# A change to a kernel

A Trainium2 kernel in raw Bass. Each change is traced through the code before it is run; then its result is given, and at the end why.

## The inputs

From the reference program:

~~~python
kernel_name = 'mk_conv_attn_hybrid_d2_conv_nchw512_r2_15d6fb'
~~~

The reference program's inputs, by name, type and shape:

~~~text
x: float32 [4, 256, 32, 32]
L0_conv_Wq: float32 [32, 256]
L0_conv_bq: float32 [32]
L0_conv_Wk: float32 [32, 256]
L0_conv_bk: float32 [32]
L0_conv_Wv: float32 [256, 256]
L0_conv_bv: float32 [256]
L0_conv_alpha: float32 [1]
L1_attn_proxy: float32 [16, 256]
L1_ffn_gate_w: float32 [8, 256]
L1_ffn_w1: float32 [8, 256, 1024]
L1_ffn_b1: float32 [8, 1024]
L1_ffn_w2: float32 [8, 1024, 256]
L1_ffn_b2: float32 [8, 256]
~~~

## The kernel

This version passes the check below. Parts that the changes do not touch are left out, as marked.

~~~python
from contextlib import ExitStack
import concourse.bass as bass
from concourse import mybir
from concourse.alu_op_type import AluOpType as ALU
F32 = mybir.dt.float32
F32R = mybir.dt.float32r
BF16 = mybir.dt.bfloat16
I32 = mybir.dt.int32
U32 = mybir.dt.uint32
ACT = mybir.ActivationFunctionType
AX = mybir.AxisListType
P = 128
B, C, N = 4, 256, 1024
KT = C // P
IT = N // P
NT = B * IT
TOK = B * N
MID = 32
HALF = 512
NP = 16
# ... lines 21 to 28 stand in the diff
LN_EPS = 1e-5
# ... lines 30 to 35 stand in the diff
def mm3(eng, out, lhs, rhs, first, last):
    (lh, ll), (rh, rl) = lhs, rhs
    eng.matmul(out, ll, rh, start=first, stop=False)
    eng.matmul(out, lh, rl, start=False, stop=False)
    return eng.matmul(out, lh, rh, start=False, stop=last)
class Fixed:
    def __init__(self, keep):
        self.proxy, self.gate = keep("proxy", [P, KT, NP]), keep("gate", [P, KT, E])
        self.causal = keep("causal", [P, P])
        self.before = keep("before", [P, P], BF16)
# ... lines 46 to 51 left out
        self.tile_id = keep("tile_id", [P, TILES])
class Norm:
    def __init__(self, keep, sem, name, fixed):
# ... lines 55 to 57 left out
        self.stat_d, self.mv_d, self.var_d, self.std_d, self.shift_d, self.done = (
            sem(name + "_" + n) for n in ("stats", "mean_var", "var", "inv_std", "shift", "applied"))
# ... lines 60 to 68 left out
    def scale_and_shift(self, pool, c):
# ... lines 70 to 73 left out
        pool.tensor_tensor(inv_std, self.mv[:, :, 1], self.fixed.eps[:, :], ALU.add).then_inc(self.var_d, 1)
# ... lines 75 to 77 left out
        pool.tensor_tensor(shift, shift, inv_std, ALU.mult).then_inc(self.shift_d, 1)
# ... lines 79 to 86 left out
def build(nc, x_ch, x_tok, wqk3, bqk3, wv_t, bv, alpha, proxy_t, gate_t, w1, b1_t, w2, b2, out):
    wsplit = nc.dram_tensor("wsplit", [E, P, WROW], F32, kind="Internal").ap()
    normed = nc.dram_tensor("normed", [TOK + P, C], F32, kind="Internal").ap()
    places = nc.dram_tensor("places", [SLOTS, 2], I32, kind="Internal").ap()
    with ExitStack() as outer:
        def sem(name):
            return outer.enter_context(nc.semaphore(name))
# ... lines 94 to 96 left out
        wbuf = keep("wbuf", [P, 2, WROW], F32R)
        ident = keep("ident", [P, P])
# ... lines 99 to 101 left out
        norm1 = Norm(keep, sem, "norm1", fixed)
        record_out = [sem(f"record_out{par}") for par in range(2)]
        stage_a(nc, sem, tok, wbuf, ident, fixed, xraw, xn, norm1, record_out, wsplit, normed, places, proxy_t, gate_t,
                x_ch, x_tok, wqk3, bqk3, wv_t, bv, alpha, w1, w2)
        tabs = keep("tabs", [P, 6, TILES], I32)
        bias1, bias2 = keep("bias1", [P, E, FT]), keep("bias2", [P, E, C])
        stage_b(nc, sem, tok, ident, fixed, xn, norm1, record_out, tabs, bias1, bias2, normed, places, b1_t, b2, out)
        stage_c(nc, sem, wbuf, ident, tabs, bias1, bias2, wsplit, normed, places, out)
def stage_a(nc, sem, tok, wbuf, ident, fixed, xraw, xn, norm1, record_out, wsplit, normed, places, proxy_t, gate_t,
            x_ch, x_tok, wqk3, bqk3, wv_t, bv, alpha, w1, w2):
    with ExitStack() as ctx:
        def sb(name, shape, dt=F32):
            return ctx.enter_context(nc.sbuf_tensor(name, shape, dt))
# ... lines 115 to 134 left out
        wqk_in, consts, x_in, tok_in = sem("a_wqk_in"), sem("a_consts"), sem("a_x_in"), sem("a_tok_in")
        ident0, ident_ok, wsm_hi, wsm_ok = sem("a_ident0"), sem("a_ident"), sem("a_wsm_hi"), sem("a_wsm")
        x_hi, x_split = sem("a_x_hi"), sem("a_x_split")
        qk_mm, qk_full, qk_hi, qk_ok = sem("a_qk_mm"), sem("a_qk_full"), sem("a_qk_hi"), sem("a_qk_ok")
        v_mm, v_full, v_hi, v_ok = sem("a_v_mm"), sem("a_v_full"), sem("a_v_hi"), sem("a_v_ok")
        scored, maxed, exped = sem("a_scored"), sem("a_maxed"), sem("a_exped")
        turned, pt_hi, pt_ok = sem("a_turned"), sem("a_pt_hi"), sem("a_pt_ok")
        recip, scaled = sem("a_recip"), sem("a_scaled")
        summed, added = sem("a_summed"), sem("a_added")
        set0, norm_set, padding_ok = sem("a_set0"), sem("a_norm_set"), sem("a_padding")
        routing_in = sem("a_routing_in")
        w_in, w_hi, w_lo = [sem("a_w1_in"), sem("a_w2_in")], sem("a_w_hi"), sem("a_w_lo")
        w_out = [[sem(f"a_w{part + 1}_out{par}") for part in range(2)] for par in range(2)]
# ... lines 148 to 153 left out
        def _(sp):
# ... lines 155 to 158 left out
            sp.dma_start(bvb[:, 0, :], bv.partition_broadcast(P)).then_inc(consts, 16)
            sp.dma_start(alb[:, :], alpha.partition_broadcast(P)).then_inc(consts, 16)
            sp.wait_ge(x_in, 16)
            sp.wait_ge(consts, 64)
            sp.dma_start(tok[:, :, :], x_tok.rearrange("(g p) c -> p g c", p=P)).then_inc(tok_in, 16)
            sp.dma_start(fixed.proxy[:, :, :], proxy_t.rearrange("(k p) n -> p k n", p=P)).then_inc(routing_in, 16)
            sp.dma_start(fixed.gate[:, :, :], gate_t.rearrange("(k p) n -> p k n", p=P)).then_inc(routing_in, 16)
            def load(e, part):
                src = (w1, w2)[part][bass.ds(e, 1)].rearrange("a (k p) f -> p (a k) f", p=P)
                dst = wraw[:, part].rearrange("p (k f) -> p k f", k=(KT, FT)[part])
                sp.dma_start(dst, src).then_inc(w_in[part], 16)
            def store(i, par, part):
                at = slice(part * W2AT, (part + 1) * W2AT)
                sp.dma_start(wsplit[bass.ds(i + 2, 1)].rearrange("a p w -> (a p) w")[:, at],
                             wbuf[:, par, at].bitcast(F32)).then_inc(w_out[par][part], 16)
            load(2, 0)
            load(2, 1)
            with sp.Fori(0, E // 2 - 1) as h:
                for par in range(2):
                    for part in range(2):
                        wait_apart(sp, w_lo, done((h * 2 + par) * 2 + part))
                        load((h * 2 + (par + 3)) % E, part)
                        store(h * 2 + par, par, part)
            for part in range(2):
                wait_apart(sp, w_lo, done((E - 2) * 2 + part))
                load(1, part)
            for s in w_out[0] + w_out[1]:
                sp.wait_ge(s, 16 * (E // 2))
            sp.wait_ge(routing_in, 32)
        @block.gpsimd
        def _(pool):
            pool.sem_inc(w_lo, CREDIT)
            for s in (v_ok, norm1.var_d, norm1.std_d, norm1.shift_d):
                pool.sem_inc(s, CREDIT)
            for s in w_out[0] + w_out[1]:
                pool.sem_inc(s, 16)
            pool.memset(ident[:, :], 0.0).then_inc(ident0, 1)
            pool.wait_ge(ident0, 1)
            pool.affine_select(out=ident[:, :], in_=ident[:, :], compare_op=ALU.not_equal, fill=1.0,
                               base=0, pattern=[[-1, P]], channel_multiplier=1).then_inc(ident_ok, 1)
            pool.memset(fixed.causal[:, :], 1.0).then_inc(set0, 1)
            pool.memset(fixed.before[:, :], 1.0).then_inc(set0, 1)
# ... lines 201 to 206 left out
            pool.iota(fixed.tile_id[:, :], pattern=[[1, TILES]], base=0, channel_multiplier=0,
# ... lines 208 to 224 left out
            pool.dma_start(normed[TOK:TOK + P, :], zero_row[:, :]).then_inc(record_out[1], 16)
            def image(b, more):
                for ch in range(4):
                    pool.wait_ge(v_hi, done(b * 4 + ch))
                    pool.tensor_tensor(vl[:, 2 * ch:2 * ch + 2, :], vf[:, ch % 2].rearrange("p (j c) -> p j c", j=2),
                                       vh[:, 2 * ch:2 * ch + 2, :].bitcast(F32), ALU.subtract).then_inc(v_ok, 1)
                for par in range(2):
                    for part in range(2):
                        if more and (par, part) == (0, 1):
                            pool.wait_ge(x_hi, b + 3)
                            pool.tensor_tensor(xl[:, :, :], xraw[:, :, :], xh[:, :, :].bitcast(F32),
                                               ALU.subtract).then_inc(x_split, 1)
                        pool.wait_ge(w_hi, (b * 4 + (par * 2 + part + 1)) * 2)
                        at, n = part * W2AT, W2AT // 2
                        pool.tensor_tensor(wbuf[:, par, at + n:at + 2 * n], wraw[:, part],
                                           wbuf[:, par, at:at + n].bitcast(F32), ALU.subtract).then_inc(w_lo, 1)
# ... lines 241 to 247 left out
        def _(act):
            for s in (exped, pt_hi, qk_full, v_hi, norm1.done):
                act.sem_inc(s, CREDIT)
            def load_x(b):
                act.dma_start(xraw[:, :, :], x_ch[bass.ds(b, 1)].rearrange("a (k p) n -> p (a k) n", p=P)
                              ).then_inc(x_in, 16)
            def whole_qk(b, kind):
                act.wait_ge(qk_mm, done(b * 2 + kind))
                act.wait_ge(turned, done(b * IT - 2 + kind))
                act.activation(qkf[:, kind], (ps_sc, ps_pt[0])[kind][0:3 * MID, :], ACT.Identity,
                               bias=bqk[:, kind:kind + 1]).then_inc(qk_full, 1)
            def image(b, more):
                def high_v(ch):
# ... lines 261 to 263 left out
                    act.activation(vh[:, 2 * ch:2 * ch + 2, :], vf[:, ch % 2], ACT.Copy).then_inc(v_hi, 1)
# ... lines 265 to 270 left out
                def hi_tile(it):
                    act.wait_ge(turned, done(b * IT + it))
                    act.wait_ge(summed, done(b * IT + it - 2))
                    act.activation(pth[:, it % 2], ps_pt[it % 2].rearrange("p (j i) -> p j i", j=IT),
                                   ACT.Copy).then_inc(pt_hi, 1)
                def weights_high(it):
                    par, part, half = it // 4, it // 2 % 2, it % 2
                    if half == 0:
                        act.wait_ge(w_in[part], (b * 2 + (par + 1)) * 16)
                        act.wait_ge(w_out[par][part], (b + 1) * 16)
                    at, n = part * W2AT, W2AT // 4
                    act.activation(wbuf[:, par, at + half * n:at + (half + 1) * n], wraw[:, part, half * n:(half + 1) * n],
                                   ACT.Copy).then_inc(w_hi, 1)
# ... lines 284 to 290 left out
                for it in range(IT):
# ... lines 292 to 299 left out
                    if it == IT - 2 and not more:
                        act.wait_ge(x_in, 16 * (B + 1))
                        norm1.apply(act, chunk_tiles(tok, 0), xn[:, 0], 0)
                    if it == 2 and more:
                        act.wait_ge(x_in, (b + 2) * 16)
                        act.wait_ge(v_mm, done(b * 4 + 3))
                        act.activation(xh[:, :, :], xraw[:, :, :], ACT.Copy).then_inc(x_hi, 1)
# ... lines 307 to 312 left out
            act.wait_ge(x_in, 16)
            for k in range(KT):
                act.activation(xh[:, k], xraw[:, k], ACT.Copy).then_inc(x_hi, 1)
# ... lines 316 to 322 left out
        def _(dve):
            for s in (norm1.stat_d, norm1.mv_d, qk_ok, v_full, maxed, pt_ok, scaled, recip, added, qk_hi):
                dve.sem_inc(s, CREDIT)
# ... lines 326 to 328 left out
            dve.tensor_tensor(wql[:, :, :, :], wq_raw[:, :, :, :], wqh[:, :, :, :].bitcast(F32), ALU.subtract).then_inc(wsm_ok, 1)
            for k in range(KT):
                dve.wait_ge(x_hi, k + 1)
                dve.tensor_tensor(xl[:, k], xraw[:, k], xh[:, k].bitcast(F32), ALU.subtract).then_inc(x_split, 1)
# ... lines 333 to 336 left out
            def stack(b, kind):
# ... lines 338 to 341 left out
                at = slice(MID, 2 * MID) if kind == 0 else slice(2 * MID, 3 * MID)
# ... lines 343 to 394 left out
        def _(pe):
# ... lines 396 to 399 left out
            def project_qk(b, kind):
# ... lines 401 to 406 left out
                for n in range(N // HALF):
                    cols = slice(n * HALF, (n + 1) * HALF)
# ... lines 409 to 412 left out
            def image(b, more):
                pe.wait_ge(pt_ok, done(b * IT - 1))
                def project_v(ch):
# ... lines 416 to 418 left out
                    for j in range(2):
                        rows = slice((2 * ch + j) * P, (2 * ch + j + 1) * P)
# ... lines 421 to 424 left out
                def score(it):
# ... lines 426 to 429 left out
                    for n in range(N // HALF):
                        cols = slice(n * HALF, (n + 1) * HALF)
# ... lines 432 to 470 left out
def stage_b(nc, sem, tok, ident, fixed, xn, norm1, record_out, tabs, bias1, bias2, normed, places, b1_t, b2, out):
    with ExitStack() as ctx:
        def sb(name, shape, dt=F32):
            return ctx.enter_context(nc.sbuf_tensor(name, shape, dt))
        def ps(name, shape):
            return ctx.enter_context(nc.psum_tensor(name, shape, F32))
# ... lines 477 to 499 left out
        count_i, tiles_i = sb("count_i", [P, E], I32), sb("tiles_i", [P, E], I32)
        n_tiles, ends = sb("n_tiles", [P, E]), sb("ends", [P, E])
        past, picked = sb("past", [P, TILES, E]), sb("picked", [P, TILES, E])
        passed, starts, first = sb("passed", [P, TILES]), sb("starts", [P, TILES]), sb("first", [P, TILES])
        expert, expert_i = sb("expert", [P, TILES]), sb("expert_i", [P, TILES], I32)
# ... lines 505 to 512 left out
        ps_count = ps_small[:, 0:E]
# ... lines 514 to 531 left out
        def steps(eng, body):
            for i in range(-2, 1):
                body(i, i % 2)
            with eng.Fori(0, CH // 2 - 2) as k:
                for j in range(2):
                    body(k * 2 + (1 + j), 1 - j)
            for i in range(CH - 3, CH + 1):
                body(i, i % 2)
# ... lines 540 to 543 left out
        def _(sp):
# ... lines 545 to 547 left out
            def body(i, par):
# ... lines 549 to 561 left out
        def _(pool):
            for s in (norm2.var_d, norm2.std_d, norm2.shift_d):
                pool.sem_inc(s, CREDIT)
            def scatter(c, par):
                wait_apart(pool, record_d, done(c))
                for k, b in [(k, b) for k in range(2) for b in range(B)]:
                    pool.indirect_dma_start(
                        out=places, out_offset=bass.IndirectOffsetOnAxis(ap=place[:, par, k, b:b + 1], axis=0),
                        in_=record[:, par, k, b, :], in_offset=None).then_inc(record_out[par], 16)
            def body(i, par):
# ... lines 572 to 584 left out
        def _(act):
# ... lines 586 to 595 left out
            def body(i, par):
# ... lines 597 to 609 left out
                if exists(far):
                    act.wait_ge(prel_d, done(far))
                    act.activation(prod_rel[:, :, :], prod_rel[:, :, :], ACT.Exp, scale=float(NP) ** -0.5).then_inc(pexp_d, 1)
# ... lines 613 to 616 left out
                if exists(far):
                    act.wait_ge(pw_mm, done(far))
                    act.wait_ge(out_mm, done(far - 2))
                    act.activation(turned_pw[:, par], ps_pw[0:NP, :].rearrange("p (b t) -> p b t", b=2 * B),
                                   ACT.Copy).then_inc(pw_turned_d, 1)
            steps(act, body)
        @block.vector
        def _(dve):
            for s in (norm2.stat_d, norm2.mv_d, prod_d, pmax_d, prel_d, psum_d, prec_d, pw_d, attn_d, tok_d, state_d,
                      logit_d, top_d, topid_d, topf_d, hot_d, chose_d, newly_d, count_d, rank_d,
                      hotrank_d, placef_d, place_d, gap_d, den_d, share_d, record_d, tokid_d):
                dve.sem_inc(s, CREDIT)
            def wide(small):
                return small.unsqueeze(2).to_broadcast([P, B, NP])
            def proxy_softmax_in(c, par):
# ... lines 632 to 637 left out
                dve.tensor_tensor(prod_rel[:, :, :], prod[:, par], wide(prod_max[:, :]), ALU.subtract).then_inc(prel_d, 1)
            def proxy_softmax_out(c):
                dve.wait_ge(pexp_d, done(c))
                dve.tensor_reduce(prod_sum[:, :], prod_rel[:, :, :], AX.X, ALU.add).then_inc(psum_d, 1)
# ... lines 642 to 645 left out
                dve.tensor_tensor(prod_w[:, :, :], prod_rel[:, :, :], wide(prod_sum[:, :]), ALU.mult).then_inc(pw_d, 1)
            def mask(c):
                dve.wait_ge(a_mm, done(c))
                dve.tensor_tensor(attn[:, :, :], ps_a[:, :].rearrange("p (b t) -> p b t", b=B),
                                  fixed.causal[:, :].unsqueeze(1).to_broadcast([P, B, P]), ALU.mult).then_inc(attn_d, 1)
            def grow_state(c, par):
                dve.wait_ge(state_mm, done(c))
                dve.wait_ge(out_mm, done(c - 1))
                dve.tensor_tensor(state[:, 1 - par], ps_pw[0:NP, :].rearrange("p (b d) -> p b d", b=B), state[:, par],
                                  ALU.add).then_inc(state_d, 1)
            def add_out(c):
                dve.wait_ge(out_mm, done(c))
                dve.tensor_tensor(chunk_tiles(tok, c), ps_out[:, :].rearrange("p (b d) -> p b d", b=B), chunk_tiles(tok, c),
                                  ALU.add).then_inc(tok_d, 1)
            def choose(c):
# ... lines 661 to 667 left out
                dve.tensor_tensor(gap[:, :], top[:, :, 1], top[:, :, 0], ALU.subtract).then_inc(gap_d, 1)
# ... lines 669 to 671 left out
            def mark(c):
# ... lines 673 to 675 left out
                for k in range(2):
                    last = dve.tensor_tensor(hot[:, k], fixed.expert_id[:, :].unsqueeze(1).to_broadcast([P, B, E]),
# ... lines 678 to 682 left out
                dve.tensor_tensor(chose[:, :, :], hot[:, 0], hot[:, 1], ALU.add).then_inc(chose_d, 1)
            def find_places(c, par):
                dve.wait_ge(rank_mm, done(c))
                dve.tensor_tensor(rank[:, :, :], ps_rank.rearrange("p (b e) -> p b e", b=B),
                                  fixed.place0[:, :].unsqueeze(1).to_broadcast([P, B, E]), ALU.add).then_inc(rank_d, 1)
                dve.wait_ge(rank_d, done(c))
                for k in range(2):
                    last = dve.tensor_tensor(hot_rank[:, k], hot[:, k], rank[:, :, :], ALU.mult)
                last.then_inc(hotrank_d, 1)
                dve.tensor_reduce(newly[:, :], chose[:, :, :].rearrange("p b e -> p e b"), AX.X, ALU.add).then_inc(newly_d, 1)
                dve.wait_ge(newly_d, done(c))
                dve.tensor_tensor(counts_m[:, :], counts_m[:, :], newly[:, :], ALU.add).then_inc(count_d, 1)
                dve.wait_ge(gexp_d, done(c))
                dve.tensor_scalar(gap_den[:, :], gap_exp[:, :], 1.0, None, ALU.add).then_inc(den_d, 1)
                dve.wait_ge(hotrank_d, done(c))
                dve.tensor_reduce(place_f[:, :, :], hot_rank[:, :, :, :], AX.X, ALU.add).then_inc(placef_d, 1)
# ... lines 699 to 707 left out
                dve.wait_ge(place_d, c * 2 + (CREDIT + 2))
                dve.tensor_scalar(fixed.token_id[:, :], fixed.token_id[:, :], float(P), None, ALU.add).then_inc(tokid_d, 1)
                dve.tensor_tensor(record[:, par, 1, :, 1].bitcast(F32), gap_exp[:, :], record[:, par, 0, :, 1].bitcast(F32),
                                  ALU.mult).then_inc(record_d, 1)
                dve.wait_ge(tokid_d, done(c))
            def body(i, par):
# ... lines 714 to 729 left out
                if exists(i):
                    choose(i)
                    mark(i)
            def make_table():
                n = 0
                def then(instruction):
                    nonlocal n
                    n += 1
                    instruction.then_inc(table_step, 1)
                    dve.wait_ge(table_step, n)
# ... lines 740 to 747 stand in the diff
                then(dve.tensor_tensor(past[:, :, :], fixed.tile_id[:, :].unsqueeze(2).to_broadcast([P, TILES, E]),
                                       per_tile(ends[:, :]), ALU.is_ge))
                then(dve.tensor_reduce(passed[:, :], past[:, :, :], AX.X, ALU.add))
# ... lines 751 to 757 stand in the diff
                dve.tensor_scalar(tabs[:, T_NEXT, :], expert[:, :], 1.0, float(E - 1), ALU.add, ALU.min)
                dve.memset(tabs[:, T_FIRST, 0:1], 0)
                dve.tensor_tensor(first[:, 1:TILES], expert[:, 1:TILES], expert[:, 0:TILES - 1], ALU.is_gt)
                then(dve.tensor_copy(expert_i[:, :], expert[:, :]))
                dve.tensor_scalar(tabs[:, T_BUFFER, :], expert_i[:, :], 1, None, ALU.bitwise_and)
                then(dve.scalar_tensor_tensor(out=tabs[:, T_FIRST, 1:TILES], in0=expert[:, 1:TILES], scalar=float(E - 1),
                                              in1=first[:, 1:TILES], op0=ALU.is_lt, op1=ALU.mult))
            dve.wait_ge(zeroed, 2)
            steps(dve, body)
            make_table()
        @block.tensor
        def _(pe):
            for s in (t1_mm, prod_mm, pw_mm, a_mm, state_mm, out_mm, t2_mm, logit_mm, rank_mm):
                pe.sem_inc(s, CREDIT)
            def turn(src, ready):
                for b in range(B):
                    for k in range(KT):
                        last = pe.transpose(ps_xt[:, (b * KT + k) * P:(b * KT + k + 1) * P], src[:, b, k * P:(k + 1) * P],
                                            ident[:, :])
# ... lines 777 to 803 left out
            def turn_products(c, par):
                pe.wait_ge(pw_d, done(c))
                pe.wait_ge(state_d, done(c - 1))
                for j, src in enumerate((prod[:, par], prod_w)):
                    for b in range(B):
                        at = (j * B + b) * P
# ... lines 810 to 823 left out
            def body(i, par):
# ... lines 825 to 852 left out
                    turn_products(far, par)
            steps(pe, body)
            pe.wait_ge(count_d, done(CH - 1))
            pe.wait_ge(logit_d, done(CH - 1))
            pe.matmul(ps_count, fixed.ones[:, :], counts_m[:, :], start=True, stop=True).then_inc(counted, 1)
T_EXPERT, T_PLACE, T_FIRST, T_NEXT, T_BUFFER, T_TOTAL = range(6)
def stage_c(nc, sem, wbuf, ident, tabs, bias1, bias2, wsplit, normed, places, out):
    with ExitStack() as ctx:
        def sb(name, shape, dt=F32):
# ... lines 862 to 889 stand in the diff
                start = lo + SLOT
                loops = (hi - 1 - AHEAD - start) // SLOT
                for u in range(lo, start):
                    body(u, u % SLOT)
                with eng.Fori(0, loops) as k:
                    for i in range(SLOT):
                        body(k * SLOT + (start + i), (start + i) % SLOT)
                u = start + loops * SLOT
            for u in range(u, end + 1):
                body(u, u % SLOT)
        def within(u, lo, hi):
            return not isinstance(u, int) or lo <= u < hi
        def all_tiles(eng, run):
            run(0, USUAL)
            with eng.If(entry(eng, T_TOTAL, 0, TILES) > USUAL):
                run(USUAL, TILES)
        def later(u, step):
            return not isinstance(u, int) or u >= step
        def entry(eng, row, u, top):
            return eng.value_load(tabs[0:1, row, bass.ds(u, 1)], min_val=0, max_val=top)
        def before(u, slot):
            return u // SLOT if isinstance(u, int) else (u - slot) // SLOT
        block = ctx.enter_context(nc.Block())
# ... lines 913 to 946 stand in the diff
                    sp.wait_ge(record_in, (TILES - AHEAD) * 16)
            all_tiles(sp, run)
        @block.gpsimd
        def _(pool):
            for s in (from_d, to_d):
# ... lines 952 to 1117 stand in the diff
           L1_attn_proxy, L1_ffn_gate_w, L1_ffn_w1, L1_ffn_b1, L1_ffn_w2, L1_ffn_b2):
    import numpy as np
    import concourse.bacc as bacc
    from concourse.bass_utils import run_bass_kernel_spmd
    flat = np.asarray(x).reshape(B, C, N)
    wq, wk, wv = (np.asarray(w) for w in (L0_conv_Wq, L0_conv_Wk, L0_conv_Wv))
    laid = {
        "x_ch": flat,
        "x_tok": flat.transpose(0, 2, 1).reshape(TOK, C),
        "wqk3": np.stack([np.tile(wq.T, (1, 3)), np.tile(wk.T, (1, 3))]),
        "bqk3": np.stack([np.tile(np.asarray(L0_conv_bq), 3), np.tile(np.asarray(L0_conv_bk), 3)], axis=1),
# ... lines 1129 to 1134 left out
        "b1_t": np.asarray(L1_ffn_b1).reshape(E, FT, P).transpose(2, 0, 1),
# ... lines 1136 to 1148 left out
~~~

## The check

Each version is built for the chip and then run in the instruction-level simulator with its race detector on. The run must end, and the outputs must be finite and agree with the reference within bounds. A version can fail by a data race, a semaphore race, a deadlock, NaN or inf, wrong values, a read of memory that it has not written, or a refusal by the build. The simulator fills memory that was never written with NaN and refuses most reads of bytes that still belong to an earlier tile.

## Change 1, to the kernel above

~~~diff
--- before.py
+++ after.py
@@ -21,8 +21,10 @@
 E, F = 8, 1024
 FT = F // P
 CAP = TOK
-TILES = 2 * TOK // P + E - 1
-USUAL = 2 * TOK // P + E // 2
+PAIR = 2 * P
+TILES = 2 * TOK // PAIR + E - 1
+USUAL = 2 * TOK // PAIR + E // 2
+QUARTERS = 4
 SLOTS = -(-(E * CAP + E * P) // (P * P)) * P * P
 WROW = 2 * KT * F + 2 * FT * C
 W2AT = 2 * KT * F
@@ -30,6 +32,8 @@
 CREDIT = 2
 def done(i):
     return i + (CREDIT + 1)
+def quarter(u, q):
+    return u * QUARTERS + (q + 1 + QUARTERS)
 def wait_apart(eng, sem, value):
     eng.wait_ge(sem, value)
     eng.nop(nofuse=True)
@@ -740,8 +744,8 @@
                 def per_tile(x):
                     return x.unsqueeze(1).to_broadcast([P, TILES, E])
                 dve.wait_ge(counted, 1)
-                then(dve.tensor_scalar(count_i[:, :], ps_count, float(P - 1), None, ALU.add))
-                then(dve.tensor_scalar(tiles_i[:, :], count_i[:, :], P.bit_length() - 1, None, ALU.arith_shift_right))
+                then(dve.tensor_scalar(count_i[:, :], ps_count, float(PAIR - 1), None, ALU.add))
+                then(dve.tensor_scalar(tiles_i[:, :], count_i[:, :], PAIR.bit_length() - 1, None, ALU.arith_shift_right))
                 then(dve.tensor_scalar(n_tiles[:, :], tiles_i[:, :], 1.0, None, ALU.max))
                 then(dve.tensor_tensor_scan(ends[:, :], fixed.ones[:, 0:E], n_tiles[:, :], 0.0, ALU.mult, ALU.add))
                 dve.tensor_copy(tabs[:, T_TOTAL, 0:1], ends[:, E - 1:E])
@@ -751,7 +755,7 @@
                 then(dve.tensor_tensor(picked[:, :, :], past[:, :, :], per_tile(n_tiles[:, :]), ALU.mult))
                 then(dve.tensor_reduce(starts[:, :], picked[:, :, :], AX.X, ALU.add))
                 then(dve.tensor_tensor(starts[:, :], fixed.tile_id[:, :], starts[:, :], ALU.subtract))
-                then(dve.scalar_tensor_tensor(out=tabs[:, T_PLACE, :], in0=passed[:, :], scalar=float(CAP // P),
+                then(dve.scalar_tensor_tensor(out=tabs[:, T_PLACE, :], in0=passed[:, :], scalar=float(CAP // PAIR),
                                               in1=starts[:, :], op0=ALU.mult, op1=ALU.add))
                 then(dve.tensor_scalar(expert[:, :], passed[:, :], float(E - 1), None, ALU.min))
                 dve.tensor_copy(tabs[:, T_EXPERT, :], expert[:, :])
@@ -862,28 +866,25 @@
             return ctx.enter_context(nc.sbuf_tensor(name, shape, dt))
         def ps(name, shape):
             return ctx.enter_context(nc.psum_tensor(name, shape, F32))
-        SLOT = 4
-        records = sb("records", [P, TILES, 2], I32)
-        from_row, to_row = sb("from_row", [P, SLOT], I32), sb("to_row", [P, 2], I32)
-        x = sb("x_rows", [P, SLOT, C])
-        xth, xtl = sb("xth", [P, 2, KT, P], F32R), sb("xtl", [P, 2, KT, P], F32R)
-        h = sb("h", [P, F])
-        hb = sb("hb", [P, FT, P])
-        g = sb("g", [P, FT, P])
-        gh, gl = sb("gh", [P, 2, FT, P], F32R), sb("gl", [P, 2, FT, P], F32R)
-        yb, y = sb("yb", [P, C]), sb("y", [P, 2, C])
-        ps_x = ps("ps_x", [P, KT * P])
-        ps_h = ps("ps_h", [P, F])
-        ps_ht = ps("ps_ht", [P, F])
+        SLOT = 3
+        records = sb("records", [P, TILES, 2, 2], I32)
+        from_row, to_row = sb("from_row", [P, SLOT, 2], I32), sb("to_row", [P, 2], I32)
+        x = sb("x_rows", [P, SLOT, 2, C])
+        xth, xtl = sb("xth", [P, KT, PAIR], F32R), sb("xtl", [P, KT, PAIR], F32R)
+        g = sb("g", [P, FT, PAIR])
+        gh, gl = sb("gh", [P, FT, PAIR], F32R), sb("gl", [P, FT, PAIR], F32R)
+        yb, y = sb("yb", [P, 2, C]), sb("y", [P, 2, C])
+        ps_x = ps("ps_x", [P, KT, PAIR])
+        ps_h = ps("ps_h", [P, FT, PAIR])
         ps_y = [ps(f"ps_y{i}", [P, HALF]) for i in range(2)]
         opening_records, first_records, record_in = sem("c_opening_records"), sem("c_first_records"), sem("c_record_in")
         w_in = [sem("c_w1_in"), sem("c_w2_in")]
         x_in = [sem(f"c_x_in{i}") for i in range(SLOT)]
         y_out, from_d, to_d = sem("c_y_out"), sem("c_from_row"), sem("c_to_row")
-        xt_mm, h_mm, ht_mm, y_mm = sem("c_xt_mm"), sem("c_h_mm"), sem("c_ht_mm"), sem("c_y_mm")
-        xh_d, h_d, g_d = sem("c_x_high"), sem("c_h"), sem("c_g")
-        xl_d, hb_d, gh_d, gl_d, yb_d, y_d = (sem("c_" + n) for n in ("x_low", "hb", "g_high", "g_low", "yb", "y"))
-        AHEAD, LEAD = 8, 5
+        xt_mm, h_mm, y_mm = sem("c_xt_mm"), sem("c_h_mm"), sem("c_y_mm")
+        xh_d, g_d = sem("c_x_high"), sem("c_g")
+        xl_d, gh_d, gl_d, yb_d, y_d = (sem("c_" + n) for n in ("x_low", "g_high", "g_low", "yb", "y"))
+        AHEAD, LEAD = 6, 3
         def steps(eng, body, lo, hi, end):
             u = lo
             if hi == USUAL:
@@ -913,34 +914,36 @@
         @block.sync
         def _(sp):
             def load_record(u, loaded):
-                at = entry(sp, T_PLACE, u, SLOTS // P - 1)
-                sp.dma_start(records[:, bass.ds(u, 1), :].rearrange("p a r -> p (a r)"),
-                             places.rearrange("(t p) r -> t p r", p=P)[bass.ds(at, 1)].rearrange("a p r -> (a p) r")
-                             ).then_inc(loaded, 16)
+                at = entry(sp, T_PLACE, u, SLOTS // PAIR - 1)
+                sp.dma_start(records[:, bass.ds(u, 1), :, :].rearrange("p a h r -> p (a h) r"),
+                             places.rearrange("(t h p) r -> t p h r", h=2, p=P)[bass.ds(at, 1)].rearrange(
+                                 "a p h r -> (a p) h r")).then_inc(loaded, 16)
             def load_weights(part, expert, buffer, cond=None):
                 at = slice(part * W2AT, (part + 1) * W2AT)
                 sp.dma_start(wbuf[:, bass.ds(buffer, 1), at].rearrange("p a w -> p (a w)").bitcast(F32),
                              wsplit[bass.ds(expert, 1)].rearrange("a p w -> (a p) w")[:, at],
                              **({} if cond is None else {"cond": cond})).then_inc(w_in[part], 16)
             for u in range(AHEAD):
-                load_record(u, opening_records if u < 2 else first_records)
+                load_record(u, opening_records if u < 1 else first_records)
             def run(lo, hi):
                 def body(u, slot):
                     if lo == 0 and within(u + AHEAD, AHEAD, TILES):
                         if later(u, 1):
                             wait_apart(sp, record_in, u * 16)
                         load_record(u + AHEAD, record_in)
-                    for part, used in enumerate((h_mm, y_mm)):
-                        t = u - 2 * part
-                        if within(t, max(lo - 1, 0), hi - 1):
-                            first = entry(sp, T_FIRST, t, 1)
-                            nxt = entry(sp, T_NEXT, t, E - 1)
-                            buffer = entry(sp, T_BUFFER, t, 1)
-                            wait_apart(sp, used, done(t - 1))
-                            if later(t, 1):
-                                wait_apart(sp, w_in[part], t * 16)
-                            load_weights(part, nxt, 1 - buffer, cond=first)
-                steps(sp, body, max(lo - 1, 0), hi, hi)
+                    if within(u, max(lo - 1, 0), hi - 1):
+                        first = entry(sp, T_FIRST, u, 1)
+                        nxt = entry(sp, T_NEXT, u, E - 1)
+                        buffer = entry(sp, T_BUFFER, u, 1)
+                        wait_apart(sp, h_mm, quarter(u - 1, QUARTERS - 1))
+                        if later(u, 1):
+                            wait_apart(sp, w_in[0], u * 16)
+                        load_weights(0, nxt, 1 - buffer, cond=first)
+                        wait_apart(sp, y_mm, done(u - 1))
+                        if later(u, 1):
+                            wait_apart(sp, w_in[1], u * 16)
+                        load_weights(1, nxt, 1 - buffer, cond=first)
+                steps(sp, body, max(lo - 1, 0), hi, hi - 2)
                 for part in range(2):
                     sp.wait_ge(w_in[part], (hi - 1) * 16)
                 if lo == 0:
@@ -952,166 +955,167 @@
                 pool.sem_inc(s, CREDIT)
             def gather(u, slot):
                 if later(u, SLOT):
-                    wait_apart(pool, x_in[slot], before(u, slot) * 16)
+                    wait_apart(pool, x_in[slot], before(u, slot) * 32)
                 if later(u, AHEAD):
                     wait_apart(pool, record_in, (u - (AHEAD - 1)) * 16)
-                pool.tensor_copy(from_row[:, slot:slot + 1], records[:, bass.ds(u, 1), 0]).then_inc(from_d, 1)
+                pool.tensor_copy(from_row[:, slot], records[:, bass.ds(u, 1), :, 0].rearrange("p a h -> p (a h)")
+                                 ).then_inc(from_d, 1)
                 if later(u, SLOT):
                     wait_apart(pool, xt_mm, done(u - SLOT))
                 wait_apart(pool, from_d, done(u))
-                pool.indirect_dma_start(out=x[:, slot, :], out_offset=None, in_=normed,
-                                        in_offset=bass.IndirectOffsetOnAxis(ap=from_row[:, slot:slot + 1], axis=0)
-                                        ).then_inc(x_in[slot], 16)
-            def scatter(u, par):
+                for half in range(2):
+                    pool.indirect_dma_start(out=x[:, slot, half, :], out_offset=None, in_=normed,
+                                            in_offset=bass.IndirectOffsetOnAxis(ap=from_row[:, slot, half:half + 1], axis=0)
+                                            ).then_inc(x_in[slot], 16)
+            def scatter_half(u, half):
+                wait_apart(pool, y_d, u * 2 + (half + 1 + CREDIT))
+                pool.indirect_dma_start(out=out, out_offset=bass.IndirectOffsetOnAxis(ap=to_row[:, half:half + 1], axis=0),
+                                        in_=y[:, half, :], in_offset=None, compute_op=ALU.add).then_inc(y_out, 16)
+            def scatter_first(u):
                 if later(u, 1):
-                    wait_apart(pool, y_out, u * 16)
-                pool.tensor_copy(to_row[:, par:par + 1], records[:, bass.ds(u, 1), 0]).then_inc(to_d, 1)
-                wait_apart(pool, y_d, done(u))
+                    wait_apart(pool, y_out, u * 32)
+                pool.tensor_copy(to_row[:, :], records[:, bass.ds(u, 1), :, 0].rearrange("p a h -> p (a h)")).then_inc(to_d, 1)
                 wait_apart(pool, to_d, done(u))
-                pool.indirect_dma_start(out=out, out_offset=bass.IndirectOffsetOnAxis(ap=to_row[:, par:par + 1], axis=0),
-                                        in_=y[:, par, :], in_offset=None, compute_op=ALU.add).then_inc(y_out, 16)
+                scatter_half(u, 0)
+            def scatter_second(u):
+                wait_apart(pool, y_out, u * 32 + 16)
+                scatter_half(u, 1)
             def run(lo, hi):
                 def body(u, slot):
+                    if within(u - 1, lo, hi):
+                        scatter_first(u - 1)
                     if within(u + LEAD, lo, hi):
                         gather(u + LEAD, (slot + LEAD) % SLOT)
-                    if within(u - 2, lo, hi):
-                        scatter(u - 2, slot % 2)
+                    if within(u - 1, lo, hi):
+                        scatter_second(u - 1)
                 for u in range(lo, min(lo + LEAD, hi)):
-                    if u == 2:
-                        wait_apart(pool, first_records, (AHEAD - 2) * 16)
+                    if u == 1:
+                        wait_apart(pool, first_records, (AHEAD - 1) * 16)
                     gather(u, u % SLOT)
-                steps(pool, body, lo, hi, hi + 1)
-                pool.wait_ge(y_out, hi * 16)
-            pool.wait_ge(opening_records, 32)
+                steps(pool, body, lo, hi, hi)
+                pool.wait_ge(y_out, hi * 32)
+            pool.wait_ge(opening_records, 16)
             all_tiles(pool, run)
         @block.scalar
         def _(act):
-            for s in (xh_d, h_d, g_d):
-                act.sem_inc(s, CREDIT)
-            def x_high(u, par):
+            act.sem_inc(xh_d, CREDIT)
+            act.sem_inc(g_d, QUARTERS)
+            def x_high(u):
                 act.wait_ge(xt_mm, done(u))
-                act.wait_ge(h_mm, done(u - 2))
-                act.activation(xth[:, par], ps_x[:, :].rearrange("p (k t) -> p k t", k=KT), ACT.Copy).then_inc(xh_d, 1)
+                act.wait_ge(h_mm, quarter(u - 1, QUARTERS - 1))
+                act.activation(xth[:, :, :], ps_x[:, :, :], ACT.Copy).then_inc(xh_d, 1)
+            def gelu(u):
+                e = entry(act, T_EXPERT, u, E - 1)
+                for q in range(QUARTERS):
+                    act.wait_ge(h_mm, quarter(u, q))
+                    act.wait_ge(gl_d, quarter(u - 1, q))
+                    for f in (2 * q, 2 * q + 1):
+                        last = act.activation(g[:, f, :], ps_h[:, f, :], ACT.Gelu_apprx_tanh,
+                                              bias=bias1[:, bass.ds(e, 1), f:f + 1].rearrange("p a f -> p (a f)"))
+                    last.then_inc(g_d, 1)
             def run(lo, hi):
                 def body(u, slot):
-                    par = slot % 2
-                    if within(u, lo, hi):
-                        act.wait_ge(h_mm, done(u))
-                        act.wait_ge(ht_mm, done(u - 1))
-                        act.activation(h[:, :], ps_h[:, :], ACT.Copy).then_inc(h_d, 1)
-                    if within(u + 2, lo, hi):
-                        x_high(u + 2, par)
-                    if within(u, lo, hi):
-                        act.wait_ge(hb_d, done(u))
-                        act.wait_ge(gl_d, done(u - 1))
-                        act.activation(g[:, :, :], hb[:, :, :], ACT.Gelu_apprx_tanh).then_inc(g_d, 1)
-                x_high(lo, lo % 2)
-                x_high(lo + 1, (lo + 1) % 2)
+                    gelu(u)
+                    if within(u + 1, lo, hi):
+                        x_high(u + 1)
+                x_high(lo)
                 steps(act, body, lo, hi, hi - 1)
             all_tiles(act, run)
         @block.vector
         def _(dve):
-            for s in (xl_d, hb_d, gh_d, gl_d, yb_d, y_d):
+            for s in (xl_d, yb_d, y_d):
                 dve.sem_inc(s, CREDIT)
-            def x_low(u, par):
+            for s in (gh_d, gl_d):
+                dve.sem_inc(s, QUARTERS)
+            def x_low(u):
                 dve.wait_ge(xh_d, done(u))
-                dve.tensor_tensor(xtl[:, par], ps_x[:, :].rearrange("p (k t) -> p k t", k=KT), xth[:, par].bitcast(F32),
-                                  ALU.subtract).then_inc(xl_d, 1)
-            def result(u, par):
+                dve.tensor_tensor(xtl[:, :, :], ps_x[:, :, :], xth[:, :, :].bitcast(F32), ALU.subtract).then_inc(xl_d, 1)
+            def result(u):
                 e = entry(dve, T_EXPERT, u, E - 1)
                 dve.wait_ge(y_mm, done(u))
-                dve.wait_ge(y_d, done(u - 1))
-                dve.tensor_tensor(yb[:, :], ps_y[par][:, 0:C], bias2[:, bass.ds(e, 1), :].rearrange("p a c -> p (a c)"),
-                                  ALU.add).then_inc(yb_d, 1)
-                if later(u, 2):
-                    dve.wait_ge(y_out, (u - 1) * 16)
-                dve.wait_ge(yb_d, done(u))
-                share = records[:, bass.ds(u, 1), 1].bitcast(F32)
-                dve.tensor_scalar(y[:, par, :], yb[:, :], share, None, ALU.mult).then_inc(y_d, 1)
+                dve.wait_ge(y_d, u * 2 + CREDIT)
+                for half in range(2):
+                    dve.tensor_tensor(yb[:, half], ps_y[half][:, 0:C], bias2[:, bass.ds(e, 1), :].rearrange("p a c -> p (a c)"),
+                                      ALU.add).then_inc(yb_d, 1)
+                for half in range(2):
+                    if later(u, 1):
+                        dve.wait_ge(y_out, (u - 1) * 32 + (half + 1) * 16)
+                    dve.wait_ge(yb_d, u * 2 + (half + 1 + CREDIT))
+                    share = records[:, bass.ds(u, 1), half, 1].bitcast(F32)
+                    dve.tensor_scalar(y[:, half, :], yb[:, half], share, None, ALU.mult).then_inc(y_d, 1)
+            def split_g(u):
+                dve.wait_ge(y_mm, done(u - 1))
+                for q in range(QUARTERS):
+                    fs = slice(2 * q, 2 * q + 2)
+                    dve.wait_ge(g_d, quarter(u, q))
+                    dve.tensor_copy(gh[:, fs], g[:, fs]).then_inc(gh_d, 1)
+                    dve.wait_ge(gh_d, quarter(u, q))
+                    dve.tensor_tensor(gl[:, fs], g[:, fs], gh[:, fs].bitcast(F32), ALU.subtract).then_inc(gl_d, 1)
             def run(lo, hi):
                 def body(u, slot):
-                    par = slot % 2
-                    if within(u - 2, lo, hi):
-                        result(u - 2, par)
+                    if within(u - 1, lo, hi):
+                        result(u - 1)
                     if within(u, lo, hi):
-                        e = entry(dve, T_EXPERT, u, E - 1)
-                        dve.wait_ge(ht_mm, done(u))
-                        dve.wait_ge(g_d, done(u - 1))
-                        bias = bias1[:, bass.ds(e, 1), :].rearrange("p a f -> p (a f)").unsqueeze(2).to_broadcast([P, FT, P])
-                        dve.tensor_tensor(hb[:, :, :], ps_ht[:, :].rearrange("p (f t) -> p f t", f=FT), bias,
-                                          ALU.add).then_inc(hb_d, 1)
-                    if within(u + 2, lo, hi):
-                        x_low(u + 2, par)
-                    if within(u, lo, hi):
-                        dve.wait_ge(g_d, done(u))
-                        dve.wait_ge(y_mm, done(u - 2))
-                        dve.tensor_copy(gh[:, par], g[:, :, :]).then_inc(gh_d, 1)
-                        dve.wait_ge(gh_d, done(u))
-                        dve.tensor_tensor(gl[:, par], g[:, :, :], gh[:, par].bitcast(F32), ALU.subtract).then_inc(gl_d, 1)
-                x_low(lo, lo % 2)
-                x_low(lo + 1, (lo + 1) % 2)
+                        split_g(u)
+                    if within(u + 1, lo, hi):
+                        x_low(u + 1)
+                x_low(lo)
                 if lo == 0:
-                    dve.wait_ge(opening_records, 32)
-                    dve.wait_ge(first_records, (AHEAD - 2) * 16)
-                steps(dve, body, lo, hi, hi + 1)
+                    dve.wait_ge(opening_records, 16)
+                    dve.wait_ge(first_records, (AHEAD - 1) * 16)
+                steps(dve, body, lo, hi, hi)
             all_tiles(dve, run)
         @block.tensor
         def _(pe):
-            for s in (xt_mm, h_mm, ht_mm, y_mm):
+            for s in (xt_mm, y_mm):
                 pe.sem_inc(s, CREDIT)
+            pe.sem_inc(h_mm, QUARTERS)
             def turn_x(u, slot):
-                pe.wait_ge(x_in[slot], (before(u, slot) + 1) * 16)
+                pe.wait_ge(x_in[slot], (before(u, slot) + 1) * 32)
                 pe.wait_ge(xl_d, done(u - 1))
-                for k in range(KT):
-                    last = pe.transpose(ps_x[:, k * P:(k + 1) * P], x[:, slot, k * P:(k + 1) * P], ident[:, :])
+                for half in range(2):
+                    for k in range(KT):
+                        last = pe.transpose(ps_x[:, k, half * P:(half + 1) * P], x[:, slot, half, k * P:(k + 1) * P], ident[:, :])
                 last.then_inc(xt_mm, 1)
-            def weights(u, part):
-                buffer = entry(pe, T_BUFFER, u, 1)
+            def weights(buffer, part):
                 both = wbuf[:, bass.ds(buffer, 1), part * W2AT:(part + 1) * W2AT].rearrange("p a w -> p (a w)")
                 rows = (KT, FT)[part]
                 return [both[:, i * W2AT // 2:(i + 1) * W2AT // 2].rearrange("p (k n) -> p k n", k=rows) for i in range(2)]
-            def layer1(u, par):
-                wh, wl = weights(u, 0)
+            def layer1(u, buffer):
+                wh, wl = weights(buffer, 0)
                 if later(u, 1):
                     pe.wait_ge(w_in[0], u * 16)
                 pe.wait_ge(xl_d, done(u))
-                pe.wait_ge(h_d, done(u - 1))
-                for n in range(F // HALF):
-                    cols = slice(n * HALF, (n + 1) * HALF)
-                    for k in range(KT):
-                        last = mm3(pe, ps_h[:, cols], (xth[:, par, k], xtl[:, par, k]), (wh[:, k, cols], wl[:, k, cols]),
-                                   k == 0, k == KT - 1)
-                last.then_inc(h_mm, 1)
-            def turn_h(u):
-                pe.wait_ge(h_d, done(u))
-                pe.wait_ge(hb_d, done(u - 1))
-                for f in range(FT):
-                    last = pe.transpose(ps_ht[:, f * P:(f + 1) * P], h[:, f * P:(f + 1) * P], ident[:, :])
-                last.then_inc(ht_mm, 1)
-            def layer2(u, par):
-                wh, wl = weights(u, 1)
+                for q in range(QUARTERS):
+                    pe.wait_ge(g_d, quarter(u - 1, q))
+                    for f in (2 * q, 2 * q + 1):
+                        cols = slice(f * P, (f + 1) * P)
+                        for k in range(KT):
+                            last = mm3(pe, ps_h[:, f, :], (wh[:, k, cols], wl[:, k, cols]), (xth[:, k], xtl[:, k]),
+                                       k == 0, k == KT - 1)
+                    last.then_inc(h_mm, 1)
+            def layer2(u, buffer):
+                wh, wl = weights(buffer, 1)
                 if later(u, 1):
                     pe.wait_ge(w_in[1], u * 16)
-                pe.wait_ge(gl_d, done(u))
-                pe.wait_ge(yb_d, done(u - 2))
+                pe.wait_ge(yb_d, u * 2 + CREDIT)
                 for f in range(FT):
-                    last = mm3(pe, ps_y[par][:, 0:C], (gh[:, par, f], gl[:, par, f]), (wh[:, f], wl[:, f]),
-                               f == 0, f == FT - 1)
+                    if f % 2 == 0:
+                        pe.wait_ge(gl_d, quarter(u, f // 2))
+                    for half in range(2):
+                        rows = slice(half * P, (half + 1) * P)
+                        last = mm3(pe, ps_y[half][:, 0:C], (gh[:, f, rows], gl[:, f, rows]), (wh[:, f], wl[:, f]),
+                                   f == 0, f == FT - 1)
                 last.then_inc(y_mm, 1)
             def run(lo, hi):
                 def body(u, slot):
-                    par = slot % 2
-                    if within(u, lo, hi):
-                        layer1(u, par)
-                    if within(u - 2, lo, hi):
-                        layer2(u - 2, par)
-                    if within(u, lo, hi):
-                        turn_h(u)
-                    if within(u + 2, lo, hi):
-                        turn_x(u + 2, (slot + 2) % SLOT)
+                    buffer = entry(pe, T_BUFFER, u, 1)
+                    layer1(u, buffer)
+                    if within(u + 1, lo, hi):
+                        turn_x(u + 1, (slot + 1) % SLOT)
+                    layer2(u, buffer)
                 turn_x(lo, lo % SLOT)
-                turn_x(lo + 1, (lo + 1) % SLOT)
-                steps(pe, body, lo, hi, hi + 1)
+                steps(pe, body, lo, hi, hi - 1)
             all_tiles(pe, run)
 INPUTS = ["x_ch", "x_tok", "wqk3", "bqk3", "wv_t", "bv", "alpha", "proxy_t", "gate_t", "w1", "b1_t", "w2", "b2"]
 def kernel(x, L0_conv_Wq, L0_conv_bq, L0_conv_Wk, L0_conv_bk, L0_conv_Wv, L0_conv_bv, L0_conv_alpha,
~~~

### Trace

1. Hunks in order.
   - Constants: `PAIR`=256, `TILES`=39, `USUAL`=36, `QUARTERS`=4.
   - `quarter(u, q)` = 4u+q+5.
   - Tile table: counts rounded by 256, `T_PLACE` in units of `PAIR`, with `CAP // PAIR`=16 per expert.
   - Stage C buffers: `SLOT`=3, records with two halves, `h`, `hb`, `ps_ht` and their semaphores removed, `AHEAD, LEAD = 6, 3`.
   - `sync`: record and weight loads, `end` = hi-2.
   - `gpsimd`: two gathers and two scatters per tile.
   - `scalar`: gelu straight from `ps_h`, by quarters.
   - `vector`: `result`, `split_g`, `x_low`.
   - `tensor`: layer 1 now gives h transposed; layer 2 gives two 128-row halves.

2. Table. `float(PAIR - 1)` with shift `PAIR.bit_length() - 1` = 8 gives ceil(count/256). There are 8192 picks, so the total is at most 32+7 = 39 = `TILES`. An expert has at most 4096 picks, 16 tiles, exactly its region of 16. Could a tail tile leave `places`? With `passed`=8 the place is 128+(tile-total), at most 128+38-32 = 134. `SLOTS` is 3*16384 = 49152, that is 192 pairs, and `entry` bounds at 191. In range. The fill of `places` is in left-out lines; its size follows `SLOTS`, which is unchanged.

3. Loop trips in `steps`. For lo=0, hi=36: start=3, loops=(36-1-6-3)//3=8, so u = 0..2 unrolled, 3..26 in the loop, then 27..end. Symbolic `within` is always true; u+6 reaches 32 < 39 and u+3 reaches 29 < 36, while u-1 starts at 2. For the second run, 36..38 are plain integers. Slots: `(start + i) % SLOT` equals u%3, since start is 3 and the stride is 3.

4. Does `before` stay exact with a stride of 3? In the loop `gather(u + LEAD, (slot + LEAD) % SLOT)` has u+3 = 3k+6+i, slot i, quotient k+2. `turn_x(u + 1, (slot + 1) % SLOT)` at i=2 has 3k+6, slot 0, quotient k+2. Exact. The divisor is no longer a power of two in a register expression; whether the builder lowers this is not visible, and no line refuses it.

5. Records. Opening: tile 0 alone, 16; first: tiles 1..5, `(AHEAD - 1) * 16` = 80. Both the pool and `vector` wait these totals. `load_record(u + AHEAD, record_in)` runs for u=0..32, 33 loads, matching `(TILES - AHEAD) * 16`; each waits `u * 16` first, so one is in flight. Gather 6 waits (6-5)*16 = 16, the load of record 6. Both sides of the DMA are [128, 2, 2]; the row is t*256+h*128+p, so each half is a 128-row run as before.

6. Gather. Two DMAs add 32 to `x_in[slot]`; `turn_x(0)` waits 32, `gather(3)` waits 1*32, `gather(36)` waits 12*32. No wait falls between the two increments. The `from_row[:, slot]` rewrite follows that wait, so the old offsets are no longer being read. `x[:, slot]` is overwritten after `xt_mm` reaches done(u-3), the transposes of that slot. The copy is [P,2] to [P,2].

7. Scatter. `scatter_first(u)` waits `y_out` u*32, rewrites `to_row`, waits `to_d`, then `y_d` at 2u+3: credit 2 plus 2u+1 results. `scatter_second` waits u*32+16, then `y_d` 2u+4. Accumulating DMAs therefore never overlap, which the Trainium skill's DMA page demands for accumulates on the same bytes. `result(u)` waits `y_out` at (u-1)*32+(half+1)*16 before writing `y[:, half]`: for u=1, 16 then 32, precisely the scatter that read that half.

8. Layer 1 and gelu. `ps_h[:, f, :]` is 1 KiB, so quarter q is one bank. The start of f=2q+1 clears the written bits of the whole bank; does it break f=2q? Its six products are already finished and only its data is read, so no. `pe.wait_ge(g_d, quarter(u - 1, q))`: at u=0, values 1..4 against credit 4; at u=1, 5..8, one per gelu quarter of tile 0. `scalar` reads bank q after `quarter(u, q)` while the array writes another bank. No collision, and a rewrite waits for the read.

9. Shapes. Stationary `wh[:, k, cols]` [128,128], moving `xth[:, k]` [128,256], output [128,256]: transposed hidden, so the bias for block f is `bias1[:, e, f]`, [P,1], matching `b1_t`'s transpose to (P,E,FT). Layer 2: `gh[:, f, rows]` [128,128] against `wh[:, f]` [128,256], giving rows by channels. The two accumulation groups interleave over `ps_y[0]` and `ps_y[1]`, separate 2 KiB banks. Operands are F32R on both sides.

10. `g`, `gh`, `gl`. Gelu waits `gl_d` quarter(u-1,q): the subtraction, ordered after the `gh` copy, has read `g`. `split_g(u)` waits `y_mm` done(u-1) before rewriting. `layer2` waits quarter(u, f//2) at even f; f=6 asks for 4u+8, the last increment. Each `gh` read follows `gh_d`.

11. x path. `ps_x` is 2*256*4 = 2 KiB, one bank, fp32 transposes with no accumulation. `turn_x(u)` waits `xl_d` done(u-1); `x_low` itself waited for `x_high`, so both readers are finished. `x_high(u)` waits quarter(u-1,3) = 4u+4, all of layer 1 of u-1; `xtl` is covered by `xh_d` after it. At u=0 the credit is 4. PSUM totals 1+4+2 = 7 banks.

12. `yb` and `ps_y`. `layer2(u)` waits `yb_d` 2u+2: both halves of every earlier tile have been read. `result(u)` waits `y_d` 2u+2 before rewriting `yb`, and `yb_d` 2u+half+3 before reading it. These match two increments per tile plus credit 2.

13. Weights. The load at the first tile t of expert e overwrites the buffer of e-1, last used at t-1; part 0 waits `h_mm` quarter(t-1,3), part 1 waits `y_mm` done(t-1). Run 1 issues t=0..34, 35 each, matching `(hi - 1) * 16`; run 2 issues 35..37, reaching 38*16. `layer1(36)` waits 36*16, supplied by t=35. The conditional form and its increment are unchanged.

14. Is there a cycle? The tensor queue in body u needs `xl_d(u)`, `g_d(u-1)`, x of u+1, `gl_d(u)` and `yb` of u-1. `vector` does `result(u-1)`, which needs layer 2 of u-1 and the scatter of u-2, then `split_g(u)`, which beyond layer 2 of u-1 needs only layer 1 and gelu. The second half of the scatter of u-2 follows `gather(u+2)`, needing `turn_x(u-1)` from body u-2. `x_low(u+1)` needs `turn_x(u+1)`, which precedes layer 2 of u. SP body u waits layer 2 of u-1, while layers of u need only SP body u-1. Every edge points backwards; the priming calls `turn_x(lo)`, `x_high(lo)`, `x_low(lo)` fit both runs.

15. Space. The stage C buffers shrink: `h`, `hb` (8 KiB) go, `g` gains 4, `x` gains 2, `yb` gains 1. Table tensors shrink with `TILES`. No pressure.

16. No fault was found. The riskiest new access is the per-quarter reuse of `ps_h` between the array and `scalar`, closed by `pe.wait_ge(g_d, quarter(u - 1, q))`. The remaining doubt is the builder's handling of the division by 3 and of register-addressed stationary weights and bias. The forecast is a pass.

Verdict before the run: it passes the check (chance of passing: 80 in 100).

### Result

The version was refused by the build.

~~~text
AssertionError: a register-held lhsT / LDWEIGHTS address is not supported with float32r operands
  line 894, in steps: body(u, u % SLOT)
  line 1113, in body: layer1(u, buffer)
  line 1094, in layer1: last = mm3(pe, ps_h[:, f, :], (wh[:, k, cols], wl[:, k, cols]), (xth[:, k], xtl[:, k]),
  line 42, in mm3: eng.matmul(out, ll, rh, start=first, stop=False)
~~~

## Trying a fix

The build refuses a matmul whose stationary operand is float32r and sits at an address held in a register. In layer1, `buffer` comes from `entry(pe, T_BUFFER, u, 1)`, and `weights` indexes the F32R tensor `wbuf` with `bass.ds(buffer, 1)`. The change moved `wh` and `wl` from the moving side to the stationary side, so the first call of `mm3` stops at `ll`. Step 16 only doubted register-addressed stationary weights. layer2 keeps its register address on the moving side and has `gh`, `gl` stationary at fixed places, so it needs nothing. The repair has to give the stationary weights a constant address and keep the transposed hidden layer. Choosing one of two constant buffers by a branch does that, without a copy of the weights or another tensor.

~~~diff
--- before.py
+++ after.py
@@ -1083,16 +1083,18 @@
                 return [both[:, i * W2AT // 2:(i + 1) * W2AT // 2].rearrange("p (k n) -> p k n", k=rows) for i in range(2)]
             def layer1(u, buffer):
-                wh, wl = weights(buffer, 0)
                 if later(u, 1):
                     pe.wait_ge(w_in[0], u * 16)
                 pe.wait_ge(xl_d, done(u))
-                for q in range(QUARTERS):
-                    pe.wait_ge(g_d, quarter(u - 1, q))
-                    for f in (2 * q, 2 * q + 1):
-                        cols = slice(f * P, (f + 1) * P)
-                        for k in range(KT):
-                            last = mm3(pe, ps_h[:, f, :], (wh[:, k, cols], wl[:, k, cols]), (xth[:, k], xtl[:, k]),
-                                       k == 0, k == KT - 1)
-                    last.then_inc(h_mm, 1)
+                pe.wait_ge(g_d, quarter(u - 1, QUARTERS - 1))
+                for side, chosen in enumerate((1 - buffer, buffer)):
+                    with pe.If(chosen > 0):
+                        wh, wl = weights(side, 0)
+                        for q in range(QUARTERS):
+                            for f in (2 * q, 2 * q + 1):
+                                cols = slice(f * P, (f + 1) * P)
+                                for k in range(KT):
+                                    last = mm3(pe, ps_h[:, f, :], (wh[:, k, cols], wl[:, k, cols]),
+                                               (xth[:, k], xtl[:, k]), k == 0, k == KT - 1)
+                            last.then_inc(h_mm, 1)
             def layer2(u, buffer):
                 wh, wl = weights(buffer, 1)
~~~

Inside each branch every matmul address is constant, and `buffer` is 0 or 1, so exactly one branch runs and `h_mm` still gains four per tile. All waits stay before the branches. The wait for the last gelu quarter of tile u-1 covers the other three, and layer2(u-1) already needed `gl_d` behind it. The new risks are a branch nested in the loop and the register use across it. A second refusal hidden behind the first is possible too. Chance of passing: 76 in 100.

The patched version passed the check.

The run confirms the cause and the patch, though the patched version was not run on a chip. The patch cures the fault: each branch has a constant weight address. One wait for all four gelu quarters replaces four, but orders nothing new, since `layer2(u - 1)` already waited for the last `gl_d` quarter. Its cost is that layer 1's matmuls stand twice in the program and that each tile passes two branches. No other printed place needs mending.

## Why change 1 failed

The deciding rule is the build's own, from its message: a float32r stationary operand needs an address fixed when the kernel is built. The register-held moving operand of `layer2` is accepted. Before the change layer 1 kept to this by its operand order: `xth[:, par, k]`, with a Python `par`, was stationary, and the weights, the only operand addressed through `T_BUFFER`, streamed past it.

On a chip. The build refuses this version, so no program exists and nothing reaches a chip.

The trace in hindsight. Step 9 went wrong by omission. It named the stationary and moving operands and closed with "Operands are F32R on both sides", but checked only shape and dtype, not addressing. The printed `bass.ds(buffer, 1)` in `weights` and the `value_load` in `entry` were enough to ask the question.

Step 16 did name "register-addressed stationary weights" as a doubt, yet left it as unspecified builder behaviour and forecast a pass.

The patched version keeps `SLOT = 3` and passes, which settles step 4's doubt about the division by 3 and step 16's about the register-addressed bias. It also bears out the buffer counts and waits of steps 5, 6, 7, 12 and 13, which the patch leaves alone.

To carry over. When a change swaps a matmul's two operands, check for each whether its address is static or register-held, as well as its shape and dtype. This build refuses a register-held float32r `lhsT`, while it accepts the register-held moving operand of `layer2` here.
